# A change to a kernel

A Trainium2 kernel in raw Bass. Each change is traced through the code before it is run; then its result is given, and at the end why.

## The inputs

From the reference program:

~~~python
kernel_name = 'mk_metaformer_d2_conv_nchw1024_r4_f7f9a3'
~~~

The reference program's inputs, by name, type and shape:

~~~text
x: float32 [32, 256, 14, 14]
L0_conv_c1_centroids: float32 [64, 16, 4]
L0_conv_c1_lut: float32 [64, 16, 64]
L0_conv_c1_invt: float32 []
L0_conv_c2_centroids: float32 [64, 16, 9]
L0_conv_c2_lut: float32 [64, 16, 64]
L0_conv_c2_invt: float32 []
L0_conv_c3_centroids: float32 [16, 16, 4]
L0_conv_c3_lut: float32 [16, 16, 256]
L0_conv_c3_invt: float32 []
L0_conv_bn1_g: float32 [64]
L0_conv_bn1_b: float32 [64]
L0_conv_bn2_g: float32 [64]
L0_conv_bn2_b: float32 [64]
L0_conv_bn3_g: float32 [256]
L0_conv_bn3_b: float32 [256]
L0_ffn_router_w: float32 [32, 256]
L0_ffn_expert_weights: float32 [32, 256, 256]
L1_conv_W1: float32 [8, 16, 256]
L1_conv_b1: float32 [8, 16]
L1_conv_W2: float32 [8, 256, 16]
L1_conv_b2: float32 [8, 256]
L1_conv_Wg: float32 [8, 256]
L1_conv_bg: float32 [8]
L1_ffn_Wm: float32 [256, 256]
L1_ffn_bm: float32 [256]
L1_ffn_expert_emb: float32 [32, 16]
L1_ffn_W1: float32 [16, 32, 128]
L1_ffn_b1: float32 [16, 128]
L1_ffn_W2: float32 [16, 128, 32]
L1_ffn_b2: float32 [16, 32]
L1_ffn_Wo: float32 [256, 256]
L1_ffn_bo: float32 [256]
~~~

## The kernel

This version passes the check below. Parts that the changes do not touch are left out, as marked.

~~~python
from contextlib import ExitStack
import concourse.bass as bass
from concourse import mybir
F32 = mybir.dt.float32
F32R = mybir.dt.float32r
U32 = mybir.dt.uint32
ALU = mybir.AluOpType
ACT = mybir.ActivationFunctionType
AX = mybir.AxisListType
B, C, HH = 32, 256, 14
HW = HH * HH
IMGS = 2
CH = IMGS * HW
T = B // IMGS
SUB = 98
NSUB = CH // SUB
# ... lines 17 to 19 left out
KC = 16
E0 = 32
# ... lines 22 to 24 left out
def wait(eng, sem, value):
    if not (isinstance(value, int) and value <= 0):
        eng.wait_ge(sem, value)
def staged(eng, front, back, count=T, slots=1, late=None):
    def step(s, i=0):
        for k in range(slots):
            for lag, part in enumerate((front, back, late)):
                t = s - lag
                if part is not None and (t >= 0 if isinstance(i, int) else True) and t < count:
                    part(k, i * 2 + t, i + t // 2, t % 2)
    first = 4
    for s in range(first):
        step(s)
    with eng.Fori(0, (count - first) // 2) as i:
        step(first, i)
        step(first + 1, i)
    for s in range(count, count + (1 if late is None else 2)):
        step(s)
def at_chunk(t, size=1):
    return slice(t * size, (t + 1) * size) if isinstance(t, int) else bass.ds(t * size, size)
def chunk_of(buf, t):
    return buf[:, :, at_chunk(t)].rearrange("p h t c -> p h (t c)")
def build(nc, x, c1T, c2T, c3T, invts, lut1, lut2, lut3, bn1, bn2, bn3, routerT, w_moe,
          se_w1T, se_b1, se_w2T, se_b2, se_wgT, se_bg, wm, bm, emb, w1, b1, w2, b2, wo, bo, out):
    with ExitStack() as ctx:
        def sb(name, shape, dt=F32):
            return ctx.enter_context(nc.sbuf_tensor(name, shape, dt))
        def sem(name):
            return nc.alloc_semaphore(name=name)
# ... lines 54 to 66 left out
        xs, vv = xv[:, 0], xv[:, 1]
# ... lines 68 to 105 left out
        lut_c = sb("c_lut_s", [128, 2, C])
# ... lines 107 to 111 left out
        psN = ps_ctx.enter_context(nc.psum_tensor("psN", [128, 2, 512], F32))
        ps4 = ps_ctx.enter_context(nc.psum_tensor("ps4", [128, 4, 512], F32))
        psM, psO = psMO[:, 0], psMO[:, 1]
        psS, psZ = ps4[:, 0:2], ps4[:, 2:4]
        ROWS = 128
# ... lines 117 to 124 stand in the diff
        x_v = x.rearrange("(t b) (h p) w -> t p h b w", b=IMGS, h=2)
        out_v = out.rearrange("(t b) (h p) w -> t p h b w", b=IMGS, h=2)
        s_const = sem("s_const")
        s_go = sem("s_go")
# ... lines 129 to 135 left out
        def dma_x(eng, t, n, u, free, need, landed):
            wait(eng, free, need)
            for h in range(2):
                src = x_v[t:t + 1] if isinstance(t, int) else x_v[bass.ds(t, 1)]
                eng.dma_start(xs[:, u, h].rearrange("p (b w) -> p b w", b=IMGS),
                              src[0, :, h]).then_inc(landed[u], 16)
        s_set = sem("s_set")
        s_iota = sem("s_iota")
        s_inv, s_cen = sem("s_inv"), [sem(f"s_cen{i}") for i in range(3)]
        s_lut = [sem(f"s_lut{i}") for i in range(3)]
# ... lines 146 to 160 left out
        def constants_pool(eng):
# ... lines 162 to 180 left out
            eng.affine_select(out=mask4[:], in_=mask4[:], compare_op=ALU.is_ge, fill=0.0, base=0,
                              pattern=[[-4, 32]], channel_multiplier=1)
            eng.affine_select(out=mask9[:], in_=mask9[:], compare_op=ALU.is_ge, fill=0.0, base=0,
                              pattern=[[-9, 8]], channel_multiplier=1)
            eng.affine_select(out=second8[:], in_=second8[:], compare_op=ALU.is_ge, fill=0.0, base=-8,
                              pattern=[[-16, 8]], channel_multiplier=1)
            eng.affine_select(out=second16[:], in_=second16[:], compare_op=ALU.is_ge, fill=0.0, base=-16,
                              pattern=[[-32, 4]], channel_multiplier=1)
            eng.affine_select(out=eq8[:], in_=eq8[:], compare_op=ALU.not_equal, fill=1.0, base=0,
                              pattern=[[-8, 16], [-1, 8]], channel_multiplier=1)
            for i in range(2):
                eng.affine_select(out=rows4[:, i], in_=rows4[:, i], compare_op=ALU.not_equal, fill=1.0, base=-16 - i,
                                  pattern=[[-32, 4]], channel_multiplier=1)
# ... lines 194 to 196 left out
            eng.affine_select(out=zv, in_=zv, compare_op=ALU.is_ge, fill=0.0, base=0,
                              pattern=[[0, 12], [-KC, 8]], channel_multiplier=1)
            eng.affine_select(out=ident[:], in_=ident[:], compare_op=ALU.not_equal, fill=1.0, base=0,
                              pattern=[[-1, 128]], channel_multiplier=1)
            eng.affine_select(out=pair_w[:], in_=pair_w[:], compare_op=ALU.not_equal, fill=0.5, base=0,
                              pattern=[[-1, 128]], channel_multiplier=1).then_inc(s_iota, 1)
            eng.wait_ge(s_iota, 2)
            eng.affine_select(out=mask4[:], in_=mask4[:], compare_op=ALU.is_ge, fill=0.0, base=3,
                              pattern=[[4, 32]], channel_multiplier=-1)
            eng.affine_select(out=mask9[:], in_=mask9[:], compare_op=ALU.is_ge, fill=0.0, base=8,
                              pattern=[[9, 8]], channel_multiplier=-1)
            eng.affine_select(out=second8[:], in_=second8[:], compare_op=ALU.is_ge, fill=0.0, base=15,
                              pattern=[[16, 8]], channel_multiplier=-1)
            eng.affine_select(out=second16[:], in_=second16[:], compare_op=ALU.is_ge, fill=0.0, base=31,
                              pattern=[[32, 4]], channel_multiplier=-1).then_inc(s_iota, 1)
        def constants_pool_late(eng):
            eng.affine_select(out=pair_w[:, 0:64], in_=pair_w[:, 0:64], compare_op=ALU.not_equal, fill=0.5, base=-64,
                              pattern=[[-1, 64]], channel_multiplier=1)
            eng.affine_select(out=pair_w[:, 64:128], in_=pair_w[:, 64:128], compare_op=ALU.not_equal, fill=0.5, base=0,
                              pattern=[[-1, 64]], channel_multiplier=1)
            zv = z_sel[:].rearrange("p j (x b) -> p (j x) b", b=8)
            eng.affine_select(out=zv, in_=zv, compare_op=ALU.is_ge, fill=0.0, base=KC - 1,
                              pattern=[[0, 12], [KC, 8]], channel_multiplier=-1)
# ... lines 220 to 228 left out
        def constants_dve_late(eng):
# ... lines 230 to 234 left out
            eng.tensor_reduce(lows[:], second16[:], AX.X, ALU.max).then_inc(s_set, 1)
            eng.wait_ge(s_set, 3)
            eng.tensor_scalar(lows[:], lows[:], -1.0, 1.0, ALU.mult, ALU.add)
            eng.tensor_scalar(in8[:, 0:1], in8[:, 1:2], -1.0, 1.0, ALU.mult, ALU.add).then_inc(s_set, 1)
# ... lines 239 to 245 left out
        class Centroids:
            def __init__(self, sb2, name, which, KP, blocks, per, groups, mask, bank):
# ... lines 248 to 258 left out
                self.small, self.w, self.cs, self.hi, self.ind = (sem(f"{name}_{x}") for x in ("small", "w", "cs", "hi", "ind"))
# ... lines 260 to 266 left out
            def spread(self, eng):
# ... lines 268 to 270 left out
                eng.tensor_tensor(self.cb[:], self.cc[:].unsqueeze(2).to_broadcast(shape), mask, ALU.mult).then_inc(self.w, 1)
                eng.tensor_tensor(self.wb[:], self.cw[:].unsqueeze(2).to_broadcast(shape), mask, ALU.mult).then_inc(self.w, 1)
# ... lines 273 to 284 left out
            def indices(self, eng):
# ... lines 286 to 290 left out
                eng.scalar_tensor_tensor(out=self.c_tm, in0=self.c_hi.bitcast(F32), scalar=row16[:, 0:1],
                                         in1=b_sel[:, 0:self.groups], op0=ALU.mult, op1=ALU.add).then_inc(self.hi, 1)
                eng.wait_ge(self.hi, 3)
                eng.scalar_tensor_tensor(out=self.ind_w[:], in0=self.c_lo, scalar=row17[:, 0:1],
                                         in1=self.c_tm, op0=ALU.mult, op1=ALU.add).then_inc(self.ind, 1)
# ... lines 296 to 326 left out
        def bn_coefs(name, halves, P, gb):
            s = sem(f"{name}_bn")
            with nc.Block() as block:
                @block.vector
                def _(eng):
                    for h in range(halves):
                        m = eng.bn_aggr(aggr[0:P, h], stats[0:P, h].rearrange("p t k -> p (t k)"))
                    m.then_inc(s, 1)
                    eng.wait_ge(s, 3)
                    g = gb[0:P].unsqueeze(1) if halves == 1 else gb[:]
                    eng.tensor_tensor(bns[0:P, 0:halves], bnt[0:P, 0:halves], g[:, :, 0], ALU.mult).then_inc(s, 1)
                    eng.wait_ge(s, 4)
                    eng.tensor_tensor(bnt[0:P, 0:halves], aggr[0:P, 0:halves, 0], bns[0:P, 0:halves],
                                      ALU.mult).then_inc(s, 1)
                    eng.wait_ge(s, 5)
                    eng.tensor_tensor(bnb[0:P, 0:halves], g[:, :, 1], bnt[0:P, 0:halves], ALU.subtract).then_inc(s, 1)
                @block.scalar
                def _(eng):
                    eng.wait_ge(s, 1)
                    eng.activation(bnt[0:P, 0:halves], aggr[0:P, 0:halves, 1], ACT.Ln,
                                   bias=eps_t[0:P, 0:1]).then_inc(s, 1)
                    eng.wait_ge(s, 2)
                    eng.activation(bnt[0:P, 0:halves], bnt[0:P, 0:halves], ACT.Exp, scale=-0.5).then_inc(s, 1)
# ... lines 350 to 353 left out
        def amm8(name, first, KP, which, lut_s, blocks, mask, Y, SR):
            per = 64 // blocks
            with phase() as c2:
                def sb2(n, shape, dt=F32):
                    return c2.enter_context(nc.sbuf_tensor(f"{name}_{n}", shape, dt))
# ... lines 359 to 384 left out
                with nc.Block() as block:
                    @block.sync
                    def _(eng):
# ... lines 388 to 415 left out
                    def _(eng):
# ... lines 417 to 450 left out
                    def _(eng):
# ... lines 452 to 584 left out
                    def _(eng):
# ... lines 586 to 645 left out
                    def _(eng):
# ... lines 647 to 691 left out
        def bn_pairs(name, gb):
            s = sem(f"{name}_bn")
            with nc.Block() as block:
                @block.tensor
                def _(eng):
                    eng.wait_ge(s, 1)
                    eng.matmul(psM[:, 0:2], pair_w[:], aggr[:, 0], start=True, stop=True).then_inc(s, 1)
                @block.vector
                def _(eng):
                    eng.bn_aggr(aggr[:, 0], stats[:, 0].rearrange("p t k -> p (t k)")).then_inc(s, 1)
                    eng.wait_ge(s, 2)
                    eng.tensor_tensor(bnt[:, 0:1], aggr[:, 0, 0:1], psM[:, 0:1], ALU.subtract)
                    eng.tensor_copy(aggr[:, 1], psM[:, 0:2]).then_inc(s, 1)
                    eng.wait_ge(s, 3)
                    eng.scalar_tensor_tensor(out=bnt[:, 1:2], in0=bnt[:, 0:1], scalar=bnt[:, 0:1], in1=aggr[:, 1, 1:2],
                                             op0=ALU.mult, op1=ALU.add).then_inc(s, 1)
                    eng.wait_ge(s, 6)
                    eng.tensor_tensor(bns[:, 0:1], bnt[:, 1:2], gb[:, 0:1], ALU.mult).then_inc(s, 1)
                    eng.wait_ge(s, 7)
                    eng.tensor_tensor(bnt[:, 0:1], aggr[:, 1, 0:1], bns[:, 0:1], ALU.mult).then_inc(s, 1)
                    eng.wait_ge(s, 8)
                    eng.tensor_tensor(bnb[:, 0:1], gb[:, 1:2], bnt[:, 0:1], ALU.subtract).then_inc(s, 1)
                @block.scalar
                def _(eng):
                    eng.wait_ge(s, 4)
                    eng.activation(bnt[:, 1:2], bnt[:, 1:2], ACT.Ln, bias=eps_t[:, 0:1]).then_inc(s, 1)
                    eng.wait_ge(s, 5)
                    eng.activation(bnt[:, 1:2], bnt[:, 1:2], ACT.Exp, scale=-0.5).then_inc(s, 1)
# ... lines 720 to 728 left out
        def pad_store(eng, quarters):
            dst = ypad_d.ap()[:, 0:B * PADHW].rearrange("c (t b r) -> b c t r", b=IMGS, r=PADHW)
            for q in quarters:
# ... lines 732 to 735 left out
                if q == PQ - 1:
                    eng.dma_start(ypad_d.ap()[:, B * PADHW:], ypad[0:WID, 0].rearrange("p r w -> p (r w)")[:, 0:64]).then_inc(s_padst[q], 16)
# ... lines 738 to 748 left out
        with phase() as c2:
            def sb2(n, shape, dt=F32):
                return c2.enter_context(nc.sbuf_tensor(f"c_{n}", shape, dt))
# ... lines 752 to 762 left out
            S = {x: sem(f"c_{x}") for x in (
# ... lines 764 to 766 left out
            with nc.Block() as block:
                @block.gpsimd
                def _(eng):
                    eng.memset(nm[:], 0.0).then_inc(S["one"], 1)
                    eng.wait_ge(S["one"], 1)
                    eng.memset(nm[:].rearrange("p s (q x) -> p (s q) x", x=32)[:, :, 16:18], 1.0).then_inc(S["one"], 1)
                    for t in range(T):
                        wait(eng, S["y"], t + 1)
                        wait(eng, S["nsc"], (t - 1) * 2)
                        eng.tensor_copy(y_r[:, t % 2], y[:, t % 3]).then_inc(S["yr"], 1)
                @block.sync
                def _(eng):
                    eng.wait_ge(s_zero, 1)
                    for q in range(ZQ):
                        eng.dma_start(xg_d.ap().rearrange("r c -> (r c)").rearrange("(q p f) -> q p f", q=ZQ, p=128)[q],
                                      zeros).then_inc(s_zf, 16)
                @block.tensor
                def _(eng):
                    for s in range(T + 4):
# ... lines 786 to 802 left out
                        if live(f):
                            wait(eng, S["yr"], f + 1)
# ... lines 805 to 839 left out
                        if live(f):
# ... lines 841 to 843 left out
                            mm.then_inc(S["tr"], 1)
# ... lines 845 to 853 left out
                def _(eng):
                    def negmax(f, b):
                        wait(eng, S["nsc"], f * 2 + b + 1)
                        if b == 0:
                            wait(eng, S["tr"], f)
# ... lines 859 to 872 left out
                    for s in range(T + 5):
# ... lines 874 to 879 left out
                        if live(l):
                            wait(eng, S["bc"], l + 1)
                            wait(eng, S["lut"], l)
                            eng.tensor_tensor(at4[:], exs[:, l % 2], ps4[:, :, 0:HALF], ALU.mult).then_inc(S["mul"], 1)
# ... lines 884 to 886 left out
                def _(eng):
                    for s in range(T + 4):
                        n, f, m, l = s, s - 1, s - 2, s - 3
                        if live(m):
                            wait(eng, S["sc"], m + 1)
                            wait(eng, S["mul"], m - 1)
                            eng.activation(exs[:, m % 2], ps4[:, :, 0:HALF], ACT.Exp).then_inc(S["exp"], 1)
                        if live(n):
                            wait(eng, S["sc"], n - 2)
                            wait(eng, S["yr"], n - 2)
                            eng.activation(y[:, n % 3], YB[:, n], ACT.Relu, bias=bnb[:, 0:1], scale=bns[:, 0:1]).then_inc(S["y"], 1)
                        if live(l - 1):
                            wait(eng, S["lut"], l)
                            eng.activation(OUT[:, :, l - 1], psMO[:, :, 0:CH], ACT.Copy).then_inc(S["out"], 1)
                        if live(f):
                            wait(eng, S["tr"], f + 1)
                            eng.activation(nmT[:], psN[:, 0, 0:CH], ACT.Copy).then_inc(S["nmt"], 1)
                        if live(m):
                            wait(eng, S["z"], m + 1)
                            eng.activation(rzb[:], psN[:, 1, 0:HALF], ACT.Ln).then_inc(S["lz"], 1)
                            wait(eng, S["lz"], m + 1)
# ... lines 908 to 914 stand in the diff
        q_stk = [sem(f"q_stk{a}") for a in range(2)]
        q_wb = [sem(f"q_wb{a}") for a in range(3)]
        q_st = [sem(f"q_st{a}") for a in range(2)]
# ... lines 918 to 924 left out
        rev_i = sb("rev_i", [SUB, NE], U32)
        wts = sb("wts", [128, CH])
        d_ctx = phase()
        def sbd(name, shape, dt=F32):
            return d_ctx.enter_context(nc.sbuf_tensor(name, shape, dt))
        w_moe_s = BIG
# ... lines 931 to 936 stand in the diff
        XB = 5
        r_ctx = ExitStack()
        def sbr(name, shape, dt=F32):
            return r_ctx.enter_context(nc.sbuf_tensor(name, shape, dt))
        router_s = sbr("router_s", [128, 2, E0])
        before = sbr("before", [SUB, SUB])
        before_r = sbr("before_r", [SUB, SUB], F32R)
# ... lines 944 to 951 stand in the diff
        sc2 = sbr("sc2", [SUB, GS, E0])
        MK = sbr("MK", [SUB, 2, GS, E0])
        MS = sbr("MS", [SUB, GS, E0], F32R)
        MM = sbr("MM", [SUB, 2, GS, E0])
        mx = sbr("mx", [SUB, 6, GS])
        sl = sbr("sl", [SUB, 2, GS])
        rows_s = sbr("rows_s", [SUB, 2, E0])
        st = sbr("st", [E0, 2, 3])
        col = sbr("col", [E0, 8])
        vec = sbr("vec", [E0, 3])
        rhs_n = sbr("rhs_n", [E0, E0])
        rhs_v = sbr("rhs_v", [E0, 3, E0])
        owned = sbr("owned", [E0, TILES])
        pre = [at[:], rz[:]]
        psL, psP = psN[:, 0], psN[:, 1]
# ... lines 967 to 973 stand in the diff
            last = 0
            for h in range(2):
# ... lines 976 to 981 left out
        with nc.Block() as block:
            @block.sync
            def _(eng):
                eng.dma_start(router_s[:], routerT.rearrange("(h p) e -> p h e", p=128)).then_inc(D["w"], 16)
                todo = sorted(range(E0), key=lambda e: (freed_by(e), e))
                def weights(chunks):
                    while todo and freed_by(todo[0]) <= chunks:
                        e = todo.pop(0)
                        wait(eng, D["pre"], freed_by(e))
                        eng.dma_start(w_moe_s[:, 512 * e:512 * e + 512].rearrange("p (h c) -> p h c", h=2),
                                      w_moe[e].rearrange("(h p) c -> p h c", p=128)).then_inc(D["wm"], 16)
                for t in range(T):
                    wait(eng, D["x1"], t - 1)
                    for h in range(2):
                        eng.dma_start(xs[:, t % 2, h].rearrange("p (b w) -> p b w", b=IMGS), x_v[t, :, h]).then_inc(d_ld[t % 2], 16)
                    weights(t - 1)
                weights(T)
                eng.wait_ge(D["wm"], 16 * E0)
# ... lines 1000 to 1005 stand in the diff
                eng.memset(st[:], 0.0)
                eng.memset(owned[:], 0.0).then_inc(D["set"], 1)
                eng.wait_ge(D["set"], 2)
                eng.affine_select(out=before[:], in_=before[:], compare_op=ALU.is_ge, fill=0.0, base=-1,
# ... lines 1010 to 1022 stand in the diff
                                xg_d.ap(), bass.IndirectOffsetOnAxis(ap=SLOT[:, t * NSUB + s, j:j + 1], axis=0),
                                xnb[:, t % XB, s], None).then_inc(d_sc[t % XB], 16)
                for b in range(XB):
                    eng.wait_ge(d_sc[b], (T - b + XB - 1) // XB * 16 * NSUB * 2)
            @block.vector
            def _(eng):
                count = [0]
                def step(ins):
                    ins.then_inc(D["chain"], 1)
                    count[0] += 1
                    eng.wait_ge(D["chain"], count[0])
                def many(i):
                    return mx[:, i].unsqueeze(2).to_broadcast([SUB, GS, E0])
# ... lines 1036 to 1040 left out
                def residual(t):
                    wait(eng, d_ld[t % 2], (t // 2 + 1) * 32)
                    wait(eng, D["relu"], t + 1)
                    eng.tensor_tensor(of_chunk(t), xs[:, t % 2], pre[t % 2], ALU.add).then_inc(D["x1"], 1)
                def deviation(t):
                    wait(eng, D["mean"], t + 1)
                    wait(eng, D["lgd"], t - 1)
                    eng.tensor_tensor(vv[:, t % 2], of_chunk(t), psM[:, 0:CH].unsqueeze(1).to_broadcast([128, 2, CH]),
                                      ALU.subtract).then_inc(D["dev"], 1)
                def normalise(t):
                    wait(eng, D["rstd"], t + 1)
                    eng.tensor_tensor(vv[:, t % 2], vv[:, t % 2], rs[:].unsqueeze(1).to_broadcast([128, 2, CH]),
                                      ALU.mult).then_inc(D["nrm"], 1)
                revb = rev[:].unsqueeze(1).to_broadcast([SUB, GS, E0])
                lgs = psL[0:SUB, 0:GS * E0].rearrange("p (s e) -> p s e", e=E0)
# ... lines 1056 to 1061 stand in the diff
                    if g == 0:
                        eng.wait_ge(D["const"], 1)
                    step(eng.scalar_tensor_tensor(out=am[:], in0=dl[:], scalar=0.0, in1=revb, op0=ALU.is_equal, op1=ALU.mult))
                    step(eng.tensor_reduce(mx[:, 1], am[:], AX.X, ALU.max))
                    step(eng.tensor_tensor(MK[:, 0], am[:], many(1), ALU.is_equal))
                    step(eng.scalar_tensor_tensor(out=sc2[:], in0=MK[:, 0], scalar=NEG, in1=dl[:], op0=ALU.mult, op1=ALU.add))
                def second_best(g):
                    wait(eng, D["e2"], g)
                    eng.tensor_reduce(mx[:, 2], sc2[:], AX.X, ALU.max).then_inc(D["top"], 1)
                    eng.wait_ge(D["top"], g + 1)
                    step(eng.tensor_tensor(am[:], sc2[:], many(2), ALU.is_equal))
                    step(eng.tensor_tensor(am[:], am[:], revb, ALU.mult))
                    step(eng.tensor_reduce(mx[:, 3], am[:], AX.X, ALU.max))
                    step(eng.tensor_tensor(MK[:, 1], am[:], many(3), ALU.is_equal))
                    wait(eng, D["rank"], g)
                    eng.tensor_tensor(MS[:], MK[:, 0], MK[:, 1], ALU.add).then_inc(D["mask"], 1)
                def grow(g):
# ... lines 1079 to 1088 left out
                    eng.tensor_scalar(rhs_n[:], before[0:E0, 0:E0], col[:, 2:3], old[:, 1:2], ALU.mult, ALU.add).then_inc(D["rhsn"], 1)
                def place(g):
# ... lines 1091 to 1095 left out
                    eng.tensor_tensor(rhs_v[:], ident[0:E0, 0:E0].unsqueeze(1).to_broadcast([E0, 3, E0]),
                                      vec[:].unsqueeze(2).to_broadcast([E0, 3, E0]), ALU.mult).then_inc(D["rhsv"], 1)
# ... lines 1098 to 1101 left out
                def slots(g):
# ... lines 1103 to 1105 left out
                    wait(eng, D["rowv"], g + 1)
# ... lines 1107 to 1113 left out
                    eng.tensor_copy(SLOT[:, part].rearrange("p s j -> p j s"), sl[:]).then_inc(D["slot"], 1)
# ... lines 1115 to 1146 left out
                        best(g)
                        second_best(g)
                shares(NGR - 1)
# ... lines 1150 to 1155 stand in the diff
                    wait(eng, D["pre"], t + 1)
                    for h in range(2):
                        m = eng.activation(pre[t % 2][:, h], pre[t % 2][:, h], ACT.Relu, bias=bnb[:, h:h + 1])
# ... lines 1159 to 1163 left out
                    wait(eng, D["log"], n + 1)
                    eng.activation(rs[:], rs[:], ACT.Exp, scale=-0.5).then_inc(D["rstd"], 1)
                def evacuate(f, k):
# ... lines 1167 to 1174 stand in the diff
                    g, placing = (s - 1) // GC - 1, s % GC == 0
                    if 0 <= n < T:
                        wait(eng, D["dev"], n + 1)
                        wait(eng, D["var"], n)
                        eng.activation(sq[:], vv[:, n % 2], ACT.Square).then_inc(D["sqr"], 1)
# ... lines 1180 to 1183 left out
                    if placing and g >= 0:
                        wait(eng, D["rows"], g + 1)
                        eng.activation(rows_s[:].rearrange("p i e -> p (i e)"), rows_ps, ACT.Copy).then_inc(D["rowv"], 1)
# ... lines 1187 to 1191 left out
                        inverse(n)
                    if not placing and g >= 0:
                        wait(eng, D["dl"], g + 1)
# ... lines 1195 to 1200 stand in the diff
                    wait(eng, D["x1"], t + 1)
                    wait(eng, D["dev"], t)
                    for h in range(2):
# ... lines 1204 to 1211 left out
                def turn(f, half):
                    if half == 0:
                        wait(eng, D["nrm"], f + 1)
                        wait(eng, D["ev"], 2 * (f - 1))
                        if f % GC == 0:
                            wait(eng, D["dl"], f // GC)
                    for k in (2 * half, 2 * half + 1):
# ... lines 1219 to 1222 left out
                        if k % 2 == 1:
                            m.then_inc(D["tr"], 1)
# ... lines 1225 to 1230 left out
                def totals(g):
                    wait(eng, D["mask"], g + 1)
                    wait(eng, D["slot"], g)
# ... lines 1234 to 1239 left out
                def ranks(g):
# ... lines 1241 to 1245 left out
                    eng.matmul(psP[0:SUB, 0:GS * E0], ones_f[0:E0, 0:SUB],
                               rhs_v[:, 0].unsqueeze(1).to_broadcast([E0, GS, E0]), start=False, stop=True).then_inc(D["rank"], 1)
# ... lines 1248 to 1250 left out
                for s in range(T + GC + 1):
                    f, n = s - 2, s - 1
                    g, placing = (s - 1) // GC - 1, s % GC == 0
# ... lines 1254 to 1265 left out
                    if not placing and 0 <= n < T:
                        variance(n)
# ... lines 1268 to 1280 stand in the diff
            @block.sync
# ... lines 1282 to 1287 stand in the diff
            def _(eng):
                def front(k, t, n, u):
                    wait_alone(eng, x_ld[u], (n + 1) * 16)
                    wait_alone(eng, X["ev"], t - 1)
                    for r in range(2):
                        for h in range(2):
                            m = eng.transpose(psS[:, u, (2 * r + h) * 128:(2 * r + h + 1) * 128],
                                              xr[:, u, r, h * 128:(h + 1) * 128], ident[:])
                    m.then_inc(X["tr"], 1)
                def back(k, t, n, u):
                    _, experts = nc.values_load_multi_w_load_instructions(
                        EID[:, at_chunk(t, 2)], [mybir.EngineType.PE], min_val=0, max_val=E0 - 1)
                    wait(eng, X["ev"], t + 1)
                    wait(eng, X["y"], t - 1)
                    for r, e in enumerate(experts):
                        for h in range(2):
                            m = eng.matmul(psZ[:, u, r * C:(r + 1) * C], xt[:, u, r, h * 128:(h + 1) * 128],
                                           w_moe_s[:, bass.ds(e * (2 * C) + h * C, C)], start=(h == 0), stop=(h == 1))
                    m.then_inc(X["mm"], 1)
                staged(eng, front, back, PAIRS, 1)
            @block.scalar
            def _(eng):
                def front(k, t, n, u):
# ... lines 1311 to 1328 stand in the diff
        NTOK = B * HW
        RT2 = 16
# ... lines 1331 to 1403 left out
        H = {k: sem(f"h_{k}") for k in ("w", "set", "scl", "w0", "y", "tr", "x2", "mean1", "dev1", "sq1", "var1", "log1", "rstd1", "n1",
                                        "ys", "gate", "max", "gexp", "hid", "div", "gtr", "gt", "bc", "mul", "w2", "sgx", "sig", "x3",
                                        "mean2", "dev2", "sq2", "var2", "log2", "rstd2", "n2", "lin", "hs", "lgd", "mx", "dl", "exp")}
        GB = 3
        h_g = [sem(f"h_g{b}") for b in range(GB)]
        f_hst = [sem(f"f_hst{u}") for u in range(2)]
        f_wst = [sem(f"f_wst{u}") for u in range(2)]
# ... lines 1411 to 1416 left out
        gath = sbd("gath", [SUB, GB, NSUB * 2, C])
# ... lines 1418 to 1432 left out
        dlf = sbd("dlf", [SUB, NSUB * NH, NE])
        exf = sbd("exf", [SUB, 2, NSUB * NH, NE])
        mxf = sbd("mxf", [SUB, NSUB * NH])
        hs = BIG[:, 2 * T * CH:2 * T * CH + 4 * CH].rearrange("p (u h c) -> p u h c", u=2, h=2)
        sq2, rs2 = ex, at[:, 0]
        psL, psE = ps4[0:SUB, 2], ps4[:, 3]
# ... lines 1439 to 1444 left out
        def both(row):
            return row.unsqueeze(1).to_broadcast([128, 2, CH])
# ... lines 1447 to 1452 stand in the diff
                    eng.dma_start(dst, src).then_inc(H["w"], 16)
                eng.wait_ge(H["set"], 1)
                for q in range(4):
                    eng.dma_start(embd[32 * q:32 * q + 32, q], emb).then_inc(H["w"], 16)
                for q in range(4):
                    eng.dma_start(w1_s[32 * q:32 * q + 32], w1).then_inc(Q["w"], 16)
# ... lines 1459 to 1467 stand in the diff
                        eng.wait_ge(f_wst[c % 2], 16)
                        eng.wait_ge(Q["hi"], 3)
# ... lines 1470 to 1478 left out
            def _(eng):
                eng.memset(embd[:], 0.0).then_inc(H["set"], 1)
                eng.iota(rev_i[:], pattern=[[-1, NE]], base=NE, channel_multiplier=0).then_inc(Q["set"], 1)
                eng.wait_ge(Q["set"], 1)
                eng.tensor_copy(rev16[:], rev_i[:]).then_inc(Q["set"], 1)
                eng.memset(foldm[:], 0.0).then_inc(Q["set"], 1)
                for r in range(4):
# ... lines 1486 to 1502 stand in the diff
                                                     scalar=P12[:, c * NSUB + s, 1:2], in1=yn[:, c % 2, s],
                                                     op0=ALU.mult, op1=ALU.add)
                        if s % 2 == 1:
                            m.then_inc(H["y"], 1)
                def add_experts(c):
                    wait(eng, H["tr"], c + 1)
                    eng.tensor_tensor(V[:, :, c], V[:, :, c], psN[:, :, 0:CH], ALU.add).then_inc(H["x2"], 1)
# ... lines 1510 to 1512 left out
                def normalise_1(c):
# ... lines 1514 to 1516 left out
                    eng.tensor_reduce(YS[:, c], OUT[:, :, c].rearrange("p h (b w) -> p h b w", b=IMGS), AX.X, ALU.add).then_inc(H["ys"], 1)
                def gate_max(c):
                    wait(eng, H["gate"], c + 1)
                    eng.tensor_reduce(gs[:, 0:1], gate_ps, AX.X, ALU.max, negate=True).then_inc(H["max"], 1)
# ... lines 1521 to 1529 left out
                def excite(c):
                    wait(eng, H["sgx"], c + 1)
                    eng.tensor_scalar(sg[:], sg[:], 1.0, None, ALU.add).then_inc(H["sig"], 1)
# ... lines 1533 to 1541 left out
                def deviation_2(c):
                    wait(eng, H["mean2"], c + 1)
                    wait(eng, H["lin"], c - 1)
                    eng.tensor_tensor(vv[:, c % 2], V[:, :, c], both(psO[:, 0:CH]), ALU.subtract).then_inc(H["dev2"], 1)
                def normalise_2(c):
                    wait(eng, H["rstd2"], c + 1)
                    eng.tensor_tensor(vv[:, c % 2], vv[:, c % 2], both(rs2), ALU.mult).then_inc(H["n2"], 1)
                def choose(c):
                    lgs = psL.rearrange("p (s e) -> p s e", e=NE)
                    wait(eng, H["lgd"], c + 1)
                    eng.tensor_reduce(mxf[:], lgs, AX.X, ALU.max).then_inc(H["mx"], 1)
                    wait(eng, H["mx"], c + 1)
# ... lines 1554 to 1558 left out
                eng.tensor_scalar(wgt[:], wgt[:], 1.0 / HW, None, ALU.mult).then_inc(H["scl"], 1)
# ... lines 1560 to 1592 left out
                        route(eng, r, steps)
                        if steps[-1] == RT2 - 1:
                            route_copy(eng, r, r)
# ... lines 1596 to 1602 stand in the diff
                    m.then_inc(H["w0"], 1)
                def square_1(c):
                    wait(eng, H["dev1"], c + 1)
                    wait(eng, H["var1"], c)
                    eng.activation(sq[:], OUT[:, :, c], ACT.Square).then_inc(H["sq1"], 1)
                def square_2(c):
                    wait(eng, H["dev2"], c + 1)
                    wait(eng, H["var2"], c)
                    eng.activation(sq2[:], vv[:, c % 2], ACT.Square).then_inc(H["sq2"], 1)
# ... lines 1612 to 1634 left out
                def gate_turned(c):
                    wait(eng, H["gtr"], c + 1)
                    eng.activation(gT[:], gt_ps, ACT.Copy).then_inc(H["gt"], 1)
# ... lines 1638 to 1668 left out
            def _(eng):
                def turn(c):
# ... lines 1671 to 1677 left out
                    m.then_inc(H["tr"], 1)
# ... lines 1679 to 1799 left out
        over = 4 * NU
# ... lines 1801 to 1842 left out
        with nc.Block() as block:
            @block.sync
            def _(eng):
                heads_load(eng, 0)
                eng.dma_start(w2_s[:], w2).then_inc(Q["wo"], 16)
                gates_load(eng, 0)
                gates_load(eng, 1)
                eng.dma_start(wo_s[:], wo.rearrange("(h p) e -> p h e", p=128)).then_inc(Q["wo"], 16)
                for k in range(SLOTS):
                    if k % 4 == 0 and k // 4 + 1 < NU:
                        heads_load(eng, k // 4 + 1)
                    for r in LOADS.get(k, ()):
                        route_load(eng, r)
                    if k in ROUTE:
                        route_store(eng, ROUTE[k], EXTRA_USE["route", k])
                    if k + 2 < NG:
                        wait(eng, q_wst, stored_gates(sum(need <= k + 2 for need in NEEDED)))
                        gates_load(eng, k + 2)
                    if k in LAST:
                        c, m_ = LAST[k]
                        wait(eng, Q["got"], EXTRA_USE["last", k] + 1)
                        for image, at_, off, n in STORES[c]:
                            eng.dma_start(out[image, m_ * 128:(m_ + 1) * 128, at_:at_ + n],
                                          fin[:, m_, off:off + n]).then_inc(q_st[m_], 16)
                for m_ in range(2):
                    eng.wait_ge(q_st[m_], stored(len(PARTS)))
            @block.gpsimd
            def _(eng):
                def split(w):
                    wait(eng, q_stk[w % 2], (w // 2 + 1) * 64)
                    wait(eng, Q["mm1"], 16 * (w - 1))
                    eng.tensor_copy(x_r[:, w % 2], stk[:, w % 2]).then_inc(Q["hi"], 1)
                    wait(eng, Q["hi"], w + 4)
                    eng.tensor_tensor(x_r[64:128, w % 2], stk[64:128, w % 2], x_r[64:128, w % 2].bitcast(F32),
                                      ALU.subtract).then_inc(Q["lo"], 1)
                    wait(eng, Q["lo"], w + 1)
                split(0)
                for w in range(NU):
                    if w + 1 < NU:
                        split(w + 1)
                    for g in range(1, 4):
                        a = 3 * w + g - 1
                        wait(eng, Q["got"], done_group(4 * w + g))
                        wait(eng, Q["acc"], a)
                        eng.tensor_tensor(gacc[:, w % 2], gacc[:, w % 2], gsum[:, a % 2], ALU.add).then_inc(Q["acc"], 1)
            @block.tensor
            def _(eng):
# ... lines 1890 to 1939 left out
            def _(eng):
                eng.preload_act_table_set("gelu_and_others")
                for m in range(4 * NG):
                    if m % 4 == 0:
                        wait(eng, Q["put"], done_group(m // 4 - 2))
                    wait(eng, Q["mm1"], m + 1)
                    eng.activation(hid[:, m % 8], psA[m % 3][:], ACT.Gelu,
                                   bias=b1_s[:, m % 16:m % 16 + 1]).then_inc(Q["gel"], 1)
            @block.vector
            def _(eng):
# ... lines 1950 to 2035 left out
~~~

## The check

Each version is built for the chip and then run in the instruction-level simulator with its race detector on. The run must end, and the outputs must be finite and agree with the reference within bounds. A version can fail by a data race, a semaphore race, a deadlock, NaN or inf, wrong values, a read of memory that it has not written, or a refusal by the build. The simulator fills memory that was never written with NaN and refuses most reads of bytes that still belong to an earlier tile. The race detector takes semaphore waits and drains, with what follows from them, as order. Queue order serves between TensorE's matmuls and transposes, except in the row-tile case below; on another engine it does not order a compute instruction's write after an earlier compute instruction's read, whatever the distance. It also counts as data races, when nothing orders them, two engines on one PSUM bank and 32-partition quadrant, reads included; two matmuls from different row tiles of one tiling mode into one bank and quadrant; and two Pool instructions in which different Q7 cores both read or both write the same 16 partitions, the cores being counted from each operand's start partition. A wait on an engine's compute instruction covers its earlier compute instructions. Most reads of SBUF or PSUM bytes last written under another tensor's name are refused, padding included.

## Change 1, to the kernel above

~~~diff
--- before.py
+++ after.py
@@ -117,8 +117,9 @@
         TILES = -(-2 * B * HW // ROWS) + E0
         TILES += -TILES % 4
         ZQ = 4 * T
-        ZF = TILES * ROWS * C // (ZQ * 128)
-        xg_d = nc.dram_tensor("xg_d", [TILES * ROWS, C], F32)
+        CW = C + 16
+        ZF = TILES * ROWS * CW // (ZQ * 128)
+        xg_d = nc.dram_tensor("xg_d", [TILES * ROWS, CW], F32)
         zeros = ex[:].rearrange("p h c -> p (h c)")[:, 0:ZF]
         s_zero, s_zf = sem("s_zero"), sem("s_zf")
         ypad_d = nc.dram_tensor("ypad_d", [WID, B * PADHW + 64], F32)
@@ -908,7 +909,7 @@
                             eng.activation(rzb[:], rzb[:], ACT.Exp, scale=-1.0).then_inc(S["rec"], 1)
         bn_coefs("c", 2, 128, gb3)
         NT = T * NSUB
-        yg_d = nc.dram_tensor("yg_d", [TILES * ROWS, C], F32)
+        yt_d = nc.dram_tensor("yt_d", [2 * B * HW, C], F32)
         Q = {k: sem(f"q_{k}") for k in ("w", "wo", "set", "hi", "lo", "mm1", "gel", "put", "got", "acc", "rt")}
         q_wst = sem("q_wst")
         q_ex = [sem(f"q_ex{a}") for a in range(2)]
@@ -931,6 +932,10 @@
         SLOT = sbd("SLOT", [SUB, NT, 2], U32)
         P12 = sbd("P12", [SUB, NT, 2])
         EID = sbd("EID", [1, TILES], U32)
+        rev_tile = sbd("rev_tile", [128, TILES])
+        FAR = 1 << 20
+        back_d = sbd("back_d", [128, 2, 2])
+        dest = sbd("dest", [128, 2, 2], U32)
         GC = 2
         NGR = T // GC
         GS = GC * NSUB
@@ -944,8 +949,9 @@
         iota_i = sbr("iota_i", [SUB, E0 + TILES + 1], U32)
         rev = sbr("rev", [SUB, E0])
         tiles_f = sbr("tiles_f", [E0, TILES])
-        expert_f = sbr("expert_f", [E0, 1])
-        xnb = sbr("xnb", [SUB, XB, NSUB, C])
+        tok_i = sbr("tok_i", [SUB, NT], U32)
+        expert_b = sbr("expert_b", [E0, 128])
+        xnb = sbr("xnb", [SUB, XB, NSUB, CW])
         dl = sbr("dl", [SUB, GS, E0])
         exa = sbr("exa", [SUB, GS, E0])
         am = sbr("am", [SUB, GS, E0])
@@ -967,7 +973,7 @@
         tot_ps, nb_ps, rows_ps = psP[0:E0, 480:481], psP[0:E0, 481:482], psP[0:SUB, 288:288 + 2 * E0]
         D = {k: sem(f"d_{k}") for k in ("w", "set", "const", "pre", "relu", "x1", "mean", "dev", "sqr", "var", "log", "rstd", "nrm",
                                         "tr", "lgd", "ev", "dl", "exp", "top", "e2", "mask", "tot", "rank", "rhsn", "nb", "rhsv", "rows",
-                                        "rowv", "slot", "own", "eid", "chain", "wm")}
+                                        "rowv", "slot", "own", "eid", "chain", "wm", "pad", "id")}
         d_ld = [sem(f"d_ld{u}") for u in range(2)]
         d_sc = [sem(f"d_sc{b}") for b in range(XB)]
         def freed_by(e):
@@ -1000,6 +1006,8 @@
             @block.gpsimd
             def _(eng):
                 eng.memset(before[:], 1.0).then_inc(D["set"], 1)
+                eng.memset(xnb[:, :, :, C:CW], 0.0).then_inc(D["pad"], 1)
+                eng.iota(tok_i[:], pattern=[[-2 * SUB, NT]], base=FAR, channel_multiplier=-2).then_inc(D["pad"], 1)
                 eng.iota(iota_i[:, 0:E0], pattern=[[-1, E0]], base=E0, channel_multiplier=0)
                 eng.iota(iota_i[:, E0:E0 + TILES], pattern=[[1, TILES]], base=0, channel_multiplier=0)
                 eng.iota(iota_i[:, E0 + TILES:], pattern=[[0, 1]], base=0, channel_multiplier=1)
@@ -1010,13 +1018,14 @@
                                   pattern=[[1, SUB]], channel_multiplier=-1).then_inc(D["set"], 1)
                 eng.tensor_copy(rev[:], iota_i[:, 0:E0])
                 eng.tensor_copy(tiles_f[:], iota_i[0:E0, E0:E0 + TILES])
-                eng.tensor_copy(expert_f[:], iota_i[0:E0, E0 + TILES:])
+                eng.tensor_copy(expert_b[:], iota_i[0:E0, E0 + TILES:].to_broadcast([E0, 128]))
                 eng.wait_ge(D["set"], 3)
                 eng.tensor_copy(before_r[:], before[:]).then_inc(D["const"], 1)
                 eng.wait_ge(s_zf, ZQ * 16)
                 for t in range(T):
                     wait(eng, D["slot"], t // GC + 1)
                     wait(eng, D["ev"], 2 * (t + 1))
+                    wait(eng, D["id"], t // GC + 1)
                     for s in range(NSUB):
                         for j in range(2):
                             eng.indirect_dma_start(
@@ -1056,6 +1065,7 @@
                 def best(g):
                     wait(eng, D["lgd"], GC * (g + 1))
                     wait(eng, D["exp"], g)
+                    wait(eng, D["id"], g)
                     step(eng.tensor_reduce(mx[:, 0], lgs, AX.X, ALU.max))
                     eng.tensor_tensor(dl[:], lgs, many(0), ALU.subtract).then_inc(D["dl"], 1)
                     eng.wait_ge(D["dl"], g + 1)
@@ -1150,6 +1160,7 @@
                 eng.tensor_scalar(owned[:], owned[:], -1.0, float(NGR), ALU.mult, ALU.add).then_inc(D["own"], 1)
                 eng.wait_ge(D["eid"], 1)
                 eng.tensor_copy(EID[:], psP[0:1, 0:TILES])
+                eng.tensor_scalar(rev_tile[:], psP[:, 0:TILES], -1.0, float(E0), ALU.mult, ALU.add)
             @block.scalar
             def _(eng):
                 def relu(t):
@@ -1167,8 +1178,15 @@
                     if k == 0:
                         wait(eng, d_sc[f % XB], f // XB * 16 * NSUB * 2)
                     wait(eng, D["tr"], 2 * f + k + 1)
-                    eng.activation(xnb[:, f % XB, 2 * k:2 * k + 2].rearrange("p s c -> p (s c)"),
-                                   ps4[0:SUB, 2 * (f % 2) + k], ACT.Copy).then_inc(D["ev"], 1)
+                    eng.activation(xnb[:, f % XB, 2 * k:2 * k + 2, 0:C],
+                                   ps4[0:SUB, 2 * (f % 2) + k].rearrange("p (s c) -> p s c", c=C), ACT.Copy).then_inc(D["ev"], 1)
+                def label(g):
+                    for i in range(GC):
+                        t = GC * g + i
+                        eng.activation(xnb[:, t % XB, :, C], tok_i[:, t * NSUB:(t + 1) * NSUB], ACT.Copy)
+                        m = eng.activation(xnb[:, t % XB, :, C + 1], mx[:, 1, i * NSUB:(i + 1) * NSUB], ACT.Copy)
+                    m.then_inc(D["id"], 1)
+                eng.wait_ge(D["pad"], 2)
                 relu(0)
                 for s in range(T + GC + 1):
                     f, n = s - 2, s - 1
@@ -1195,6 +1213,7 @@
                         eng.activation(exa[:], dl[:], ACT.Exp).then_inc(D["exp"], 1)
                         wait(eng, D["top"], g + 1)
                         eng.activation(mx[:, 5], mx[:, 2], ACT.Exp).then_inc(D["e2"], 1)
+                        label(g)
             @block.tensor
             def _(eng):
                 def mean(t):
@@ -1268,13 +1287,13 @@
                     if s < T:
                         mean(s)
                 eng.wait_ge(D["own"], 1)
-                eng.matmul(psP[0:1, 0:TILES], expert_f[:], owned[:], start=True, stop=True).then_inc(D["eid"], 1)
+                eng.matmul(psP[:, 0:TILES], expert_b[:], owned[:], start=True, stop=True).then_inc(D["eid"], 1)
         r_ctx.close()
-        X = {k: sem(f"x_{k}") for k in ("tr", "ev", "mm", "y")}
+        X = {k: sem(f"x_{k}") for k in ("tr", "ev", "mm", "id", "ix", "y")}
         x_ld = [sem(f"x_ld{u}") for u in range(2)]
         x_st = [sem(f"x_st{u}") for u in range(2)]
         PAIRS = TILES // 2
-        xr = vv[:].rearrange("p u h c -> p (u h c)")[:, 0:4 * C].rearrange("p (u r c) -> p u r c", u=2, r=2)
+        xr = vv[:].rearrange("p u h c -> p (u h c)")[:, 0:4 * CW].rearrange("p (u r c) -> p u r c", u=2, r=2)
         xt = xs[:].rearrange("p u h c -> p (u h c)")[:, 0:4 * C].rearrange("p (u r c) -> p u r c", u=2, r=2)
         yr = [b[:].rearrange("p h c -> p (h c)")[:, 0:2 * C] for b in (ex, sq)]
         with nc.Block() as block:
@@ -1282,6 +1301,7 @@
             def _(eng):
                 def front(k, t, n, u):
                     wait(eng, X["tr"], t - 1)
+                    wait(eng, X["ix"], t - 1)
                     eng.dma_start(xr[:, u], xg_d.ap()[at_chunk(t, 2 * ROWS)].rearrange("(r p) c -> p r c", p=ROWS)).then_inc(x_ld[u], 16)
                 staged(eng, front, None, PAIRS, 1)
             @block.tensor
@@ -1311,18 +1331,32 @@
                     wait(eng, X["tr"], t + 1)
                     wait(eng, X["mm"], t - 1)
                     eng.activation(xt[:, u].rearrange("p r c -> p (r c)"), psS[:, u], ACT.Copy).then_inc(X["ev"], 1)
-                def late(k, t, n, u):
+                staged(eng, front, None, PAIRS, 1)
+            @block.gpsimd
+            def _(eng):
+                def late(t, u):
+                    wait(eng, X["ix"], t + 1)
                     wait(eng, X["y"], t + 1)
-                    eng.dma_start(yg_d.ap()[at_chunk(t, 2 * ROWS)].rearrange("(r p) c -> p r c", p=ROWS),
-                                  yr[u].rearrange("p (r c) -> p r c", r=2)).then_inc(x_st[u], 16)
-                staged(eng, front, None, PAIRS, 1, late=late)
+                    for r in range(2):
+                        eng.indirect_dma_start(yt_d.ap(), bass.IndirectOffsetOnAxis(ap=dest[:, u, r:r + 1], axis=0),
+                                               yr[u][:, r * C:(r + 1) * C], None, bounds_check=2 * B * HW - 1, oob_is_err=False).then_inc(x_st[u], 16)
+                for t in range(PAIRS):
+                    late(t, t % 2)
                 for u in range(2):
-                    eng.wait_ge(x_st[u], PAIRS // 2 * 16)
+                    eng.wait_ge(x_st[u], PAIRS // 2 * 32)
             @block.vector
             def _(eng):
                 def back(k, t, n, u):
+                    tile = rev_tile[:, at_chunk(t, 2)]
+                    wait(eng, X["tr"], t + 1)
+                    wait(eng, x_st[u], n * 32)
+                    for r in range(2):
+                        m = eng.scalar_tensor_tensor(out=back_d[:, u, r:r + 1], in0=xr[:, u, r, C + 1:C + 2], scalar=tile[:, r:r + 1],
+                                                     in1=xr[:, u, r, C:C + 1], op0=ALU.is_equal, op1=ALU.add)
+                    m.then_inc(X["id"], 1)
+                    wait(eng, X["id"], t + 1)
+                    eng.tensor_scalar(dest[:, u], back_d[:, u], -1.0, float(FAR + 1), ALU.mult, ALU.add).then_inc(X["ix"], 1)
                     wait(eng, X["mm"], t + 1)
-                    wait(eng, x_st[u], n * 16)
                     eng.tensor_copy(yr[u], psZ[:, u]).then_inc(X["y"], 1)
                 staged(eng, None, back, PAIRS, 1)
         UT = 256
@@ -1447,6 +1481,15 @@
         with nc.Block() as block:
             @block.sync
             def _(eng):
+                def load_experts(c):
+                    wait(eng, H["w0"], c - GB + 1)
+                    wait(eng, H["y"], 2 * (c - GB + 1))
+                    eng.dma_start(gath[:, c % GB].rearrange("p (s j) c -> p s j c", j=2),
+                                  yt_d.ap()[2 * c * CH:2 * (c + 1) * CH].rearrange("(s p j) c -> p s j c", p=SUB, j=2)
+                                  ).then_inc(h_g[c % GB], 16)
+                AHEAD = 8
+                for c in range(GB):
+                    load_experts(c)
                 for dst, src in ((w1t[:], se_w1T.rearrange("(h p) e -> p h e", p=128)), (wgt[:], se_wgT.rearrange("(h p) e -> p h e", p=128)),
                                  (w2t[:], se_w2T), (b1t[:], se_b1), (b2t[:], se_b2), (bgt[:], se_bg),
                                  (wm_s[:], wm.rearrange("(h p) e -> p h e", p=128)), (bm_s[:], bm)):
@@ -1459,9 +1502,13 @@
                 eng.dma_start(b1_s[:], b1).then_inc(Q["w"], 16)
                 eng.dma_start(b2_s[:], b2).then_inc(Q["w"], 16)
                 eng.dma_start(bo_s[:], bo).then_inc(Q["w"], 16)
+                for c in range(GB, AHEAD):
+                    load_experts(c)
                 for c in range(T):
                     wait(eng, H["hs"], c + 1)
                     eng.dma_start(hs_d.ap().rearrange("(h p) (t c) -> t p h c", h=2, t=T)[c], hs[:, c % 2]).then_inc(f_hst[c % 2], 16)
+                    if c + AHEAD < T:
+                        load_experts(c + AHEAD)
                     wait(eng, H["exp"], c + 1)
                     eng.dma_start(ex_d.ap()[c], exf[:, c % 2].rearrange("p s e -> p (s e)")).then_inc(f_wst[c % 2], 16)
                     if 2 <= c < 2 + EARLY:
@@ -1486,17 +1533,10 @@
                     eng.wait_ge(Q["set"], r + 3)
                     eng.affine_select(out=foldm[:], in_=foldm[:], compare_op=ALU.not_equal, fill=1.0,
                                       base=-32 * r, pattern=[[-1, HD]], channel_multiplier=1).then_inc(Q["set"], 1)
-                for c in range(T):
-                    wait(eng, H["w0"], c - GB + 1)
-                    wait(eng, H["y"], 2 * (c - GB + 1))
-                    for s in range(NSUB):
-                        for j in range(2):
-                            eng.indirect_dma_start(gath[:, c % GB, 2 * s + j], None, yg_d.ap(),
-                                                   bass.IndirectOffsetOnAxis(ap=SLOT[:, c * NSUB + s, j:j + 1], axis=0)).then_inc(h_g[c % GB], 16)
             @block.vector
             def _(eng):
                 def weigh_second(c):
-                    wait(eng, h_g[c % GB], (c // GB + 1) * 16 * NSUB * 2)
+                    wait(eng, h_g[c % GB], (c // GB + 1) * 16)
                     wait(eng, H["w0"], c + 1)
                     for s in range(NSUB):
                         m = eng.scalar_tensor_tensor(out=yn[:, c % 2, s], in0=gath[:, c % GB, 2 * s + 1],
@@ -1596,7 +1636,7 @@
             @block.scalar
             def _(eng):
                 def weigh_first(c):
-                    wait(eng, h_g[c % GB], (c // GB + 1) * 16 * NSUB * 2)
+                    wait(eng, h_g[c % GB], (c // GB + 1) * 16)
                     wait(eng, H["tr"], c - 1)
                     for s in range(NSUB):
                         m = eng.activation(yn[:, c % 2, s], gath[:, c % GB, 2 * s], ACT.Copy, scale=P12[:, c * NSUB + s, 0:1])
~~~

### Trace

1. Hunks in order.
- `CW = C + 16` = 272; `ZF`, `xg_d` widen.
- `yg_d` becomes `yt_d` [12544, 256].
- New `rev_tile`, `back_d`, `dest`, `FAR` = 2^20.
- `tok_i`, `expert_b`; `xnb` rows widen to 272.
- Semaphores `pad`, `id`.
- Pool: memset of pad columns, `iota(tok_i)`, broadcast copy to `expert_b`, scatter waits `D["id"]`.
- `best` waits `D["id"]`; `rev_tile` from `psP`.
- Scalar: `evacuate` writes 0:C; new `label(g)`.
- `eid` matmul covers 128 partitions.
- X block: `id`, `ix`; `xr` widens; store moves to a Pool scatter; Vector forms `dest`.
- H block: Pool gather replaced by `load_experts` on sync; `h_g` counts become 16 per chunk.

2. Constants. HW=196, CH=392, T=16, NSUB=4, NT=64, GS=8, NGR=8. TILES = 98+32 = 130, padded to 132. ZF = 132·128·272/(64·128) = 561 exactly (before 528); 64·128·561 = 16896·272, so the fill covers `xg_d`. `ex` is the same buffer as `sq2`, written from [128,2,392], so 784 columns ≥ 561. The memset before `s_zero` is left out; whether it covers 561 columns is not shown. `xr` needs 1088 of 1568 columns of `vv`. `xnb` grows 5·4·16·4 = 1280 bytes per partition; no total can be formed.

3. Index arithmetic. `tok_i[p,n]` = FAR − 2(98n+p) = FAR − 2·tok. Column C+1 holds `mx[:,1]`, the maximum of `am` = 32 − e1. `rev_tile` = 32 − EID. `back_d` = [rev == tile] + FAR − 2·tok; `dest` = 2·tok + 1 − eq, so best gives 2·tok, second 2·tok+1. `load_experts` reads "(s p j)" from row 2·c·CH, which is 2·tok + j; this matches `gath[..., 2*s]` with `P12[...,0]`. Zero rows give `dest` ≥ 2^20, above `bounds_check`, skipped. All values are below 2^24, exact in fp32.

4. `label(g)` writes `xnb[:, t % XB, :, C]` for t = 2g, 2g+1. Are earlier scatters from that slot complete? Scalar runs `label(g)` at odd s with g = (s−1)//2 − 1, so s = 2g+3, after `wait(D["dl"], g+1)`. `best(g)` raises `dl` after `D["lgd"] ≥ 2(g+1)`. The slot guard is `wait(d_sc[f % XB], f // XB * 128)` in `evacuate(f,0)`, with f = s−2. At s = 2g+3, f = 2g+1. For g=3: t=6 uses slot 1, last scattered for chunk 1; `evacuate(6,0)` at s=8 waited `d_sc[1] ≥ 128`. t=7 uses slot 2, guarded by `evacuate(7,0)` at s=9. The calls of `evacuate` are left out (1180–1183, 1187–1191), but `label` is the last statement of the loop body, so calls for f = s−2 stand before it in the queue and its wait holds the sequencer. On the printed indexing this closes. Only 128 counts per chunk are in flight per slot semaphore.

5. `label` reads `mx[:,1]`, written by Vector in `best(g)` after `dl`. `wait(D["top"], g+1)` precedes `label`; `top` is raised in `second_best(g)`, after `best(g)`, and covers earlier Vector instructions. The next write, in `best(g+1)`, follows `wait(D["id"], g+1)`. `tok_i` and the memset are covered by `wait_ge(D["pad"], 2)`. The scatter waits `id ≥ t//2+1`. Deadlock? `label(g)` needs only `best(g)`/`second_best(g)`, which need `id ≥ g`; scatter of chunk f−5 needs a label of an earlier group. No cycle.

6. Pool neighbours. The check counts two Pool instructions that nothing orders and in which different cores both read or both write the same 16 partitions. All new operands start at partition 0, so core k meets partitions 16k.. in each. `expert_b` is written under its name; it reads `iota_i` after `wait_ge(D["set"], 2)`, and the second `set` increment is on `memset(owned)`, after the iotas. PE reads `expert_b` after `own`, which follows Vector's `wait_ge(D["const"], 1)`; `const` is on a later Pool instruction. Closed.

7. `psP[:, 0:132]` matmul, bank 1 of `psN`, now all four quadrants. Earlier users of that bank: Scalar's `rows_ps` copy (partitions 0–97, `rowv`), Vector's reads. The matmul waits `own ≥ 1`, Vector's instruction after all `slots(g)`, which wait `rowv ≥ g+1`; so Scalar's last copy and Vector's reads are covered. `start=True` with K=32, M=128, N=132 fits a bank. Both readers, `EID` and `rev_tile`, are on Vector after `eid ≥ 1`. `rev_tile` is read in the next block.

8. X block, Vector `back(t)`. It reads `xr[:,u,r,C:C+2]` after `tr ≥ t+1`; the transpose followed `x_ld[u]`, so the load has landed by transitivity. Reload at t+2 waits `ix ≥ t+1`, later on Vector than those reads. `back_d[:,u]` rewrite at t+2: its reader raised `ix` at t; `wait(x_st[u], n*32)` needs Pool's scatters of t, issued after `ix ≥ t+1`. The same wait closes the rewrite of `dest[:,u]` and `yr[u]`. Counts: t=0,1 wait 0; t=2 waits 32 = two DMAs of t=0; t=65, n=32, waits 1024; final 33·32 = 1056 = `PAIRS // 2 * 32`. Scatters of t+2 need `ix ≥ t+3`, raised after the wait, so no other increments meet it. Both SBUF inputs and the scalar start at partition 0. Inside `Fori` the scalar `tile[:, r:r+1]` has a register offset from `bass.ds`; the Trainium skill does not say whether that is accepted for a pointer scalar.

9. Scalar `staged(eng, front, None, ...)` loses `late` and its `X["y"]` wait; that wait moves to Pool. The indirect DMA on Pool agrees with the Trainium skill page "DMA: Bandwidth & Descriptors", which also demands unique destination indices: valid `dest` values are unique as each (token, choice) owns one row. The scatters of different pairs touch disjoint rows of `yt_d`; all 12544 rows are written if every token has two distinct experts. Whether the detector treats each indirect write as the whole tensor is not shown; the printed rows are disjoint.

10. H block, sync queue. The loads now share a queue with other DMAs. `load_experts(0..2)` wait nothing. Then constants, then `load_experts(3..7)`: c=7 waits `w0 ≥ 5`, `y ≥ 10`, so chunks 0–4 weighed, before any `hs` or `ex_d` store issues. Does weighing chunk 4 need the store of chunk 0? `weigh_first(c)` waits `tr ≥ c−1` only, but the engines run a skewed pipeline in order. `hs` and `exf` are double buffered, so writing `hs` for chunk 2 needs `f_hst[0]`. In the loop, `load_experts(c+8)` needs `w0 ≥ c+6` and stands before the `ex_d` store of c and the `hs` store of c+1. The writer of `exf` for c+2 needs that store; no cycle arises if weighing chunk c+5 is queued before the `exp` of chunk c+2, a skew of at least 3–4 stages. The chain weigh, turn, two norms, gate, excite, linear has many stages, but the step order (1560–1592, 1638–1668) is left out. `embd` (waits `H["set"]`) and weights are issued before the first blocking load, so constants do not deadlock. `h_g[b]` has one DMA in flight, guarded by `w0` and `y`.

11. Weighing. No printed line shows an unordered access, a wrong count or a wrong index. Remaining risks: a sync-queue cycle if the skew is short (step 10), the `label` write to `xnb`, closed by `wait(eng, d_sc[f % XB], ...)` in `evacuate`, the zero width of step 2, and the register-offset scalar. The riskiest new access is that `xnb` label write. The forecast is a pass.

Verdict before the run: it passes the check (chance of passing: 62 in 100).

### Result

The version passed the check. It also gave the right result on a Trainium2 chip.

## Why change 1 passed

A near version failed with a data race:

~~~text
RaceCondition: Single-core race (core 0)
WRITE(yt_d) without proper synchronization with prior op WRITE(yt_d) that updates x_st0 to 592, but this WRITE only waited on x_st0 >= 576. Both are SDMA packets (numbered per (queue, engine) ring, over the whole run, in the order their producers registered them): prior is packets on SWDGE queue 0 (qPoolDynamic) engines 8,9,10,11,12,13,14,15 (#200 on engine 0); current is packets on SWDGE queue 0 (qPoolDynamic) engines 13,14,15 (#203 on engine 0): the two DMAs spray these bytes over their engines differently (or the simulator does not know which engine moves which byte of one of them, as for a [cut]
[cut]
~~~

From that version to this one (the hunks that bear on the fault; 2 others are left out):

~~~diff
--- before.py
+++ after.py
@@ -910,5 +910,5 @@
         bn_coefs("c", 2, 128, gb3)
         NT = T * NSUB
-        yt_d = nc.dram_tensor("yt_d", [2 + 2 * B * HW, C], F32)
+        yt_d = nc.dram_tensor("yt_d", [2 * B * HW, C], F32)
         Q = {k: sem(f"q_{k}") for k in ("w", "wo", "set", "hi", "lo", "mm1", "gel", "put", "got", "acc", "rt")}
         q_wst = sem("q_wst")
@@ -934,4 +934,6 @@
         EID = sbd("EID", [1, TILES], U32)
         rev_tile = sbd("rev_tile", [128, TILES])
+        FAR = 1 << 20
+        back_d = sbd("back_d", [128, 2, 2])
         dest = sbd("dest", [128, 2, 2], U32)
         GC = 2
@@ -1006,5 +1008,5 @@
                 eng.memset(before[:], 1.0).then_inc(D["set"], 1)
                 eng.memset(xnb[:, :, :, C:CW], 0.0).then_inc(D["pad"], 1)
-                eng.iota(tok_i[:], pattern=[[2 * SUB, NT]], base=2, channel_multiplier=2).then_inc(D["pad"], 1)
+                eng.iota(tok_i[:], pattern=[[-2 * SUB, NT]], base=FAR, channel_multiplier=-2).then_inc(D["pad"], 1)
                 eng.iota(iota_i[:, 0:E0], pattern=[[-1, E0]], base=E0, channel_multiplier=0)
                 eng.iota(iota_i[:, E0:E0 + TILES], pattern=[[1, TILES]], base=0, channel_multiplier=0)
@@ -1338,5 +1340,5 @@
                     for r in range(2):
                         eng.indirect_dma_start(yt_d.ap(), bass.IndirectOffsetOnAxis(ap=dest[:, u, r:r + 1], axis=0),
-                                               yr[u][:, r * C:(r + 1) * C], None).then_inc(x_st[u], 16)
+                                               yr[u][:, r * C:(r + 1) * C], None, bounds_check=2 * B * HW - 1, oob_is_err=False).then_inc(x_st[u], 16)
                 for t in range(PAIRS):
                     late(t, t % 2)
@@ -1350,7 +1352,9 @@
                     wait(eng, x_st[u], n * 32)
                     for r in range(2):
-                        m = eng.scalar_tensor_tensor(out=dest[:, u, r:r + 1], in0=xr[:, u, r, C + 1:C + 2], scalar=tile[:, r:r + 1],
-                                                     in1=xr[:, u, r, C:C + 1], op0=ALU.not_equal, op1=ALU.add)
-                    m.then_inc(X["ix"], 1)
+                        m = eng.scalar_tensor_tensor(out=back_d[:, u, r:r + 1], in0=xr[:, u, r, C + 1:C + 2], scalar=tile[:, r:r + 1],
+                                                     in1=xr[:, u, r, C:C + 1], op0=ALU.is_equal, op1=ALU.add)
+                    m.then_inc(X["id"], 1)
+                    wait(eng, X["id"], t + 1)
+                    eng.tensor_scalar(dest[:, u], back_d[:, u], -1.0, float(FAR + 1), ALU.mult, ALU.add).then_inc(X["ix"], 1)
                     wait(eng, X["mm"], t + 1)
                     eng.tensor_copy(yr[u], psZ[:, u]).then_inc(X["y"], 1)
~~~

The weak place is the Pool scatter into `yt_d`. The slots of `xg_d` that no token fills stay zero, labels included, and they are scattered too.

In the near version `dest` was `not_equal` of column C+1 and `tile`, plus column C. Both columns are zero in an empty slot, so every empty slot pointed at row 0 or 1, the two spare rows of `2 + 2 * B * HW`. `late` issues two DMAs per pair with no wait between them. The message fits: 576 = 18·32 is `wait(eng, x_st[u], n * 32)` at n = 18, u = 0, pair 36. The prior write brings `x_st0` to 592 = 576 + 16, which is r = 0 of pair 36. The current write is r = 1 of that pair or a DMA of pair 37, whose Vector step waits on `x_st1` and on no higher count of `x_st0`; its packet number, three later, suggests r = 1 of pair 37. The message does not name the row.

The rule comes from the Trainium skill, "DMA: Bandwidth & Descriptors": the same queue or engine does not order two DMAs, only the completion semaphore does. The message agrees.

The passing version adds no wait between the scatters (its wait on `X["id"]` only orders `back_d` before `dest`); it removes the shared rows. The iota stores `FAR` − 2·tok, and `dest` = `FAR + 1` − `back_d`, giving 2·tok or 2·tok + 1 for a token, each row once. An empty slot gives `FAR` or `FAR + 1`, above `bounds_check=2 * B * HW - 1` = 12543, and `oob_is_err=False` drops the write. The chip run gave the right result.

The trace in hindsight. No step that the verdict rests on is false; step 10 says that `weigh_first(c)` waits `tr ≥ c−1` only, but it also waits on `h_g`. Step 3 decided it: "Zero rows give `dest` ≥ 2^20, above `bounds_check`, skipped"; step 9 added the unique rows. Step 11 ranked the `label` write to `xnb` riskiest and did not list the empty slots, where the near version failed; step 9 did not treat the two DMAs of one pair separately. Steps 2 (zero width), 4 (calls of `evacuate`), 7 (`own` after `slots(g)`) and 10 (pipeline skew) rested on left-out lines. The run settles these for the tested inputs, along with the register-offset scalar of step 8 and the doubt of step 9: the detector did not count each indirect write as the whole tensor.

To carry over. When a gather is turned into an indirect scatter, compute the destination index of the empty or padding slots as well as the real ones. If they share a spare row, DMAs in flight together write the same bytes unordered, so check that a bound skips them or a completion wait separates the DMAs.
